# Tail of the routed MoE layer: per-tick schedule of the expert-output gathers, and the engine that applies the combine weights for the last dense quad

A Trainium2 kernel in raw Bass, reviewed for correctness before it was run.

## The reference

~~~python
import numpy as np
import jax
import jax.numpy as jnp
def _softmax(x, axis=-1):
    return jax.nn.softmax(x, axis=axis)
def _gelu(x):
    return jax.nn.gelu(x, approximate=True)
def _silu(x):
    return jax.nn.silu(x)
def _sigmoid(x):
    return jax.nn.sigmoid(x)
def _layernorm(x, axis=-1, eps=1e-05):
    m = jnp.mean(x, axis=axis, keepdims=True)
    v = jnp.var(x, axis=axis, keepdims=True)
    return (x - m) / jnp.sqrt(v + eps)
def _scatter_add(tgt, idx, src, axis=0):
    return tgt.at[idx].add(src)
def _segment_sum(src, seg, n):
    return jax.ops.segment_sum(src, seg, n)
kernel_name = 'mk_seq_postln_d2_jaxref_r8_69c835'
def setup_inputs(seed: int=0):
    np.random.seed(seed)
    _w = jnp.asarray
    def _L0_attn_setup():
        import jax, jax.numpy as jnp
        import numpy as np
        import math
        D_MODEL = 256
        N_HEADS = 16
        D_HEAD = 128
        BATCH = 2
        SEQ = 256
        key = jax.random.key(seed)
        ks = jax.random.split(key, 5)
        std = 0.02
        x = jax.random.normal(ks[0], (BATCH, SEQ, D_MODEL), dtype=jnp.float32)
        W_Q = std * jax.random.normal(ks[1], (N_HEADS, D_HEAD, D_MODEL), dtype=jnp.float32)
        W_K = std * jax.random.normal(ks[2], (N_HEADS, D_HEAD, D_MODEL), dtype=jnp.float32)
        W_V = std * jax.random.normal(ks[3], (N_HEADS, D_HEAD, D_MODEL), dtype=jnp.float32)
        W_O = std * jax.random.normal(ks[4], (N_HEADS, D_MODEL, D_HEAD), dtype=jnp.float32)
        return {'x': x, 'W_Q': W_Q, 'W_K': W_K, 'W_V': W_V, 'W_O': W_O}
    _L0_attn_in = _L0_attn_setup()
    def _L0_ffn_setup():
        import jax, jax.numpy as jnp
        import numpy as np
        HID = 256
        N_EXP = 32
        F_EXP = 96
        TOP_K = 6
        F_SH = 192
        B, S = (1, 128)
        key = jax.random.key(seed)
        ks = jax.random.split(key, 8)
        s = 0.02
        return {'hidden_states': jax.random.normal(ks[0], (B, S, HID), dtype=jnp.float32), 'gate_w': jax.random.normal(ks[1], (HID, N_EXP), dtype=jnp.float32) * s, 'wg': jax.random.normal(ks[2], (N_EXP, HID, F_EXP), dtype=jnp.float32) * s, 'wu': jax.random.normal(ks[3], (N_EXP, HID, F_EXP), dtype=jnp.float32) * s, 'wd': jax.random.normal(ks[4], (N_EXP, F_EXP, HID), dtype=jnp.float32) * s, 'sg': jax.random.normal(ks[5], (HID, F_SH), dtype=jnp.float32) * s, 'su': jax.random.normal(ks[6], (HID, F_SH), dtype=jnp.float32) * s, 'sd': jax.random.normal(ks[7], (F_SH, HID), dtype=jnp.float32) * s}
    _L0_ffn_in = _L0_ffn_setup()
    def _L1_attn_setup():
        import jax, jax.numpy as jnp
        import numpy as np
        B_, S, H = (2, 256, 256)
        E = 2 * H
        P = 64
        NH = E // P
        N = 64
        G = 1
        K = 4
        CS = 32
        CONV_DIM = E + 2 * G * N
        PROJ = E + CONV_DIM + NH
        EPS = 1e-06
        def segment_sum(a):
            l = a.shape[-1]
            a_exp = jnp.broadcast_to(a[..., None], (*a.shape, l))
            a_exp = jnp.where(jnp.tril(jnp.ones((l, l), bool), -1), a_exp, 0.0)
            s = jnp.cumsum(a_exp, axis=-2)
            return jnp.where(jnp.tril(jnp.ones((l, l), bool), 0), s, -jnp.inf)
        key = jax.random.key(seed)
        ks = jax.random.split(key, 8)
        s = 0.02
        return {'x': jax.random.normal(ks[0], (B_, S, H), jnp.float32), 'in_proj_w': jax.random.normal(ks[1], (PROJ, H), jnp.float32) * s, 'conv_w': jax.random.normal(ks[2], (CONV_DIM, K), jnp.float32) * s, 'conv_b': jnp.zeros((CONV_DIM,), jnp.float32), 'dt_bias': jax.random.uniform(ks[3], (NH,), jnp.float32, 0.0, 1.0), 'A_log': jnp.log(jax.random.uniform(ks[4], (NH,), jnp.float32, 1.0, 16.0)), 'D': jnp.ones((NH,), jnp.float32), 'norm_w': jnp.ones((E,), jnp.float32), 'out_proj_w': jax.random.normal(ks[5], (H, E), jnp.float32) * s}
    _L1_attn_in = _L1_attn_setup()
    def _L1_ffn_setup():
        import jax, jax.numpy as jnp
        import numpy as np
        H = 256
        I = 176
        E = 16
        G = 4
        TOPK_GROUP = 2
        K = 4
        SI = 2 * I
        SCALE = 1.0
        NORM = True
        B, S = (4, 64)
        def _swiglu(h):
            g, u = jnp.split(h, 2, axis=-1)
            return jax.nn.silu(g) * u
        def _combine_weights(xt, gate_w):
            T = xt.shape[0]
            scores = jax.nn.softmax(xt @ gate_w.T, axis=-1)
            group_scores = scores.reshape(T, G, E // G).max(axis=-1)
            _, gidx = jax.lax.top_k(group_scores, TOPK_GROUP)
            gmask = jnp.zeros((T, G), bool).at[jnp.arange(T)[:, None], gidx].set(True)
            emask = jnp.repeat(gmask, E // G, axis=1)
            masked = jnp.where(emask, scores, 0.0)
            w, eidx = jax.lax.top_k(masked, K)
            if NORM:
                w = w / (w.sum(-1, keepdims=True) + 1e-20)
            w = w * SCALE
            return jnp.zeros((T, E), xt.dtype).at[jnp.arange(T)[:, None], eidx].add(w)
        key = jax.random.key(seed)
        ks = jax.random.split(key, 6)
        sc = lambda fan_in: 1.0 / np.sqrt(fan_in)
        return {'x': jax.random.normal(ks[0], (B, S, H), jnp.float32), 'gate_w': jax.random.normal(ks[1], (E, H), jnp.float32) * sc(H), 'expert_up_w': jax.random.normal(ks[2], (E, 2 * I, H), jnp.float32) * sc(H), 'expert_down_w': jax.random.normal(ks[3], (E, H, I), jnp.float32) * sc(I), 'shared_up_w': jax.random.normal(ks[4], (2 * SI, H), jnp.float32) * sc(H), 'shared_down_w': jax.random.normal(ks[5], (H, SI), jnp.float32) * sc(SI)}
    _L1_ffn_in = _L1_ffn_setup()
    _d = {'L0_attn_x': _L0_attn_in['x'], 'L0_attn_W_Q': _L0_attn_in['W_Q'], 'L0_attn_W_K': _L0_attn_in['W_K'], 'L0_attn_W_V': _L0_attn_in['W_V'], 'L0_attn_W_O': _L0_attn_in['W_O'], 'L0_ffn_gate_w': _L0_ffn_in['gate_w'], 'L0_ffn_wg': _L0_ffn_in['wg'], 'L0_ffn_wu': _L0_ffn_in['wu'], 'L0_ffn_wd': _L0_ffn_in['wd'], 'L0_ffn_sg': _L0_ffn_in['sg'], 'L0_ffn_su': _L0_ffn_in['su'], 'L0_ffn_sd': _L0_ffn_in['sd'], 'L1_attn_in_proj_w': _L1_attn_in['in_proj_w'], 'L1_attn_conv_w': _L1_attn_in['conv_w'], 'L1_attn_conv_b': _L1_attn_in['conv_b'], 'L1_attn_dt_bias': _L1_attn_in['dt_bias'], 'L1_attn_A_log': _L1_attn_in['A_log'], 'L1_attn_D': _L1_attn_in['D'], 'L1_attn_norm_w': _L1_attn_in['norm_w'], 'L1_attn_out_proj_w': _L1_attn_in['out_proj_w'], 'L1_ffn_gate_w': _L1_ffn_in['gate_w'], 'L1_ffn_expert_up_w': _L1_ffn_in['expert_up_w'], 'L1_ffn_expert_down_w': _L1_ffn_in['expert_down_w'], 'L1_ffn_shared_up_w': _L1_ffn_in['shared_up_w'], 'L1_ffn_shared_down_w': _L1_ffn_in['shared_down_w']}
    _x0 = _d['L0_attn_x']
    _d['L0_attn_x'] = jax.random.normal(jax.random.fold_in(jax.random.key(seed), 1), (8, 256, 256), dtype=_x0.dtype)
    del _x0
    return _d
def reference(L0_attn_x, L0_attn_W_Q, L0_attn_W_K, L0_attn_W_V, L0_attn_W_O, L0_ffn_gate_w, L0_ffn_wg, L0_ffn_wu, L0_ffn_wd, L0_ffn_sg, L0_ffn_su, L0_ffn_sd, L1_attn_in_proj_w, L1_attn_conv_w, L1_attn_conv_b, L1_attn_dt_bias, L1_attn_A_log, L1_attn_D, L1_attn_norm_w, L1_attn_out_proj_w, L1_ffn_gate_w, L1_ffn_expert_up_w, L1_ffn_expert_down_w, L1_ffn_shared_up_w, L1_ffn_shared_down_w):
    def _L0_attn_ref(x, W_Q, W_K, W_V, W_O):
        import jax, jax.numpy as jnp
        import numpy as np
        import math
        D_MODEL = 256
        N_HEADS = 16
        D_HEAD = 128
        BATCH = 2
        SEQ = 256
        d_head = W_Q.shape[1]
        seq_len = x.shape[1]
        scale = 1.0 / math.sqrt(d_head)
        q = jnp.einsum('bsd,hed->bhse', x, W_Q)
        k = jnp.einsum('bsd,hed->bhse', x, W_K)
        v = jnp.einsum('bsd,hed->bhse', x, W_V)
        scores = jnp.einsum('bhse,bhme->bhsm', q, k) * scale
        causal = jnp.triu(jnp.ones((seq_len, seq_len), dtype=bool), k=1)
        scores = jnp.where(causal, jnp.float32(-1000000000.0), scores)
        pattern = jax.nn.softmax(scores, axis=-1)
        z = jnp.einsum('bhsm,bhme->bhse', pattern, v)
        out = jnp.einsum('bhse,hde->bsd', z, W_O)
        return out
    def _L0_ffn_ref(hidden_states, gate_w, wg, wu, wd, sg, su, sd):
        import jax, jax.numpy as jnp
        import numpy as np
        HID = 256
        N_EXP = 32
        F_EXP = 96
        TOP_K = 6
        F_SH = 192
        B, S = (1, 128)
        orig_shape = hidden_states.shape
        x = hidden_states.reshape(-1, HID)
        scores = jax.nn.sigmoid(x @ gate_w)
        topk_w, topk_i = jax.lax.top_k(scores, TOP_K)
        topk_w = topk_w / (jnp.sum(topk_w, axis=-1, keepdims=True) + 1e-20)
        combine = jnp.sum(jax.nn.one_hot(topk_i, N_EXP, dtype=topk_w.dtype) * topk_w[..., None], axis=1)
        g = jnp.einsum('td,edf->tef', x, wg)
        u = jnp.einsum('td,edf->tef', x, wu)
        act = jax.nn.silu(g) * u
        routed = jnp.einsum('tef,efd,te->td', act, wd, combine)
        routed = routed.reshape(orig_shape)
        shared = jax.nn.silu(hidden_states @ sg) * (hidden_states @ su) @ sd
        return routed + shared
    def _L1_attn_ref(x, in_proj_w, conv_w, conv_b, dt_bias, A_log, D, norm_w, out_proj_w):
        import jax, jax.numpy as jnp
        import numpy as np
        B_, S, H = (2, 256, 256)
        E = 2 * H
        P = 64
        NH = E // P
        N = 64
        G = 1
        K = 4
        CS = 32
        CONV_DIM = E + 2 * G * N
        PROJ = E + CONV_DIM + NH
        EPS = 1e-06
        def segment_sum(a):
            l = a.shape[-1]
            a_exp = jnp.broadcast_to(a[..., None], (*a.shape, l))
            a_exp = jnp.where(jnp.tril(jnp.ones((l, l), bool), -1), a_exp, 0.0)
            s = jnp.cumsum(a_exp, axis=-2)
            return jnp.where(jnp.tril(jnp.ones((l, l), bool), 0), s, -jnp.inf)
        b, s, _ = x.shape
        proj = x @ in_proj_w.T
        gate, hBC, dt = jnp.split(proj, [E, E + CONV_DIM], axis=-1)
        xp = jnp.pad(hBC, ((0, 0), (K - 1, 0), (0, 0)))
        conv = sum((xp[:, k:k + s, :] * conv_w[:, k] for k in range(K))) + conv_b
        hBC = jax.nn.silu(conv)
        h, Bm, Cm = jnp.split(hBC, [E, E + G * N], axis=-1)
        dt = jax.nn.softplus(dt + dt_bias)
        A = -jnp.exp(A_log)
        h = h.reshape(b, s, NH, P)
        Bm = jnp.tile(Bm.reshape(b, s, G, N), (1, 1, NH // G, 1))
        Cm = jnp.tile(Cm.reshape(b, s, G, N), (1, 1, NH // G, 1))
        pad = -s % CS
        D_res = D[:, None] * jnp.pad(h, ((0, 0), (0, pad), (0, 0), (0, 0)))
        h = h * dt[..., None]
        A_d = A * dt
        def chunk(t):
            t = jnp.pad(t, ((0, 0), (0, pad)) + ((0, 0),) * (t.ndim - 2))
            return t.reshape(b, -1, CS, *t.shape[2:])
        hc, Ac, Bc, Cc = (chunk(h), chunk(A_d), chunk(Bm), chunk(Cm))
        Ac = jnp.transpose(Ac, (0, 3, 1, 2))
        A_cs = jnp.cumsum(Ac, axis=-1)
        L = jnp.exp(segment_sum(Ac))
        Gm = jnp.einsum('bclhn,bcshn->bclsh', Cc, Bc)
        M = Gm * jnp.transpose(L, (0, 2, 3, 4, 1))
        Y_diag = jnp.einsum('bclsh,bcshp->bclhp', M, hc)
        decay = jnp.exp(A_cs[..., -1:] - A_cs)
        Bdec = Bc * jnp.transpose(decay, (0, 2, 3, 1))[..., None]
        states = jnp.einsum('bclhn,bclhp->bchpn', Bdec, hc)
        states = jnp.concatenate([jnp.zeros_like(states[:, :1]), states], axis=1)
        A_last = jnp.pad(A_cs[..., -1], ((0, 0), (0, 0), (1, 0)))
        dchunk = jnp.transpose(jnp.exp(segment_sum(A_last)), (0, 3, 2, 1))
        new_states = jnp.einsum('bzjh,bzhpn->bjhpn', dchunk, states)
        states = new_states[:, :-1]
        sdo = jnp.exp(A_cs)
        Y_off = jnp.einsum('bclhn,bchpn->bclhp', Cc, states) * jnp.transpose(sdo, (0, 2, 3, 1))[..., None]
        y = (Y_diag + Y_off).reshape(b, -1, NH, P) + D_res
        y = y[:, :s].reshape(b, s, E)
        yf = y * jax.nn.silu(gate)
        var = jnp.mean(yf * yf, axis=-1, keepdims=True)
        yn = norm_w * (yf * jax.lax.rsqrt(var + EPS))
        return yn @ out_proj_w.T
    def _L1_ffn_ref(x, gate_w, expert_up_w, expert_down_w, shared_up_w, shared_down_w):
        import jax, jax.numpy as jnp
        import numpy as np
        H = 256
        I = 176
        E = 16
        G = 4
        TOPK_GROUP = 2
        K = 4
        SI = 2 * I
        SCALE = 1.0
        NORM = True
        B, S = (4, 64)
        def _swiglu(h):
            g, u = jnp.split(h, 2, axis=-1)
            return jax.nn.silu(g) * u
        def _combine_weights(xt, gate_w):
            T = xt.shape[0]
            scores = jax.nn.softmax(xt @ gate_w.T, axis=-1)
            group_scores = scores.reshape(T, G, E // G).max(axis=-1)
            _, gidx = jax.lax.top_k(group_scores, TOPK_GROUP)
            gmask = jnp.zeros((T, G), bool).at[jnp.arange(T)[:, None], gidx].set(True)
            emask = jnp.repeat(gmask, E // G, axis=1)
            masked = jnp.where(emask, scores, 0.0)
            w, eidx = jax.lax.top_k(masked, K)
            if NORM:
                w = w / (w.sum(-1, keepdims=True) + 1e-20)
            w = w * SCALE
            return jnp.zeros((T, E), xt.dtype).at[jnp.arange(T)[:, None], eidx].add(w)
        Bq, Sq, _ = x.shape
        xt = x.reshape(-1, H)
        cw = _combine_weights(xt, gate_w)
        out = jnp.zeros_like(xt)
        for e in range(E):
            a = _swiglu(xt @ expert_up_w[e].T)
            out = out + cw[:, e:e + 1] * (a @ expert_down_w[e].T)
        out = out + _swiglu(xt @ shared_up_w.T) @ shared_down_w.T
        return out.reshape(Bq, Sq, H)
    x = L0_attn_x
    x = _layernorm(x + _L0_attn_ref(x, L0_attn_W_Q, L0_attn_W_K, L0_attn_W_V, L0_attn_W_O), axis=-1)
    x = _layernorm(x + _L0_ffn_ref(x, L0_ffn_gate_w, L0_ffn_wg, L0_ffn_wu, L0_ffn_wd, L0_ffn_sg, L0_ffn_su, L0_ffn_sd), axis=-1)
    x = _layernorm(x + _L1_attn_ref(x, L1_attn_in_proj_w, L1_attn_conv_w, L1_attn_conv_b, L1_attn_dt_bias, L1_attn_A_log, L1_attn_D, L1_attn_norm_w, L1_attn_out_proj_w), axis=-1)
    x = _layernorm(x + _L1_ffn_ref(x, L1_ffn_gate_w, L1_ffn_expert_up_w, L1_ffn_expert_down_w, L1_ffn_shared_up_w, L1_ffn_shared_down_w), axis=-1)
    return x
_drawn_inputs = setup_inputs
def setup_inputs(seed=0):
    import zlib
    import numpy as np
    out = dict(_drawn_inputs(seed))
    spreads = {'L1_attn_conv_b': (0.0, 0.1), 'L1_attn_D': (1.0, 0.2), 'L1_attn_norm_w': (1.0, 0.2)}
    factors = {'L0_attn_W_Q': 4.271,
     'L0_attn_W_K': 4.769,
     'L0_ffn_gate_w': 4.82,
     'L0_ffn_wg': 3.934,
     'L0_ffn_wu': 4.467,
     'L0_ffn_wd': 4.152,
     'L1_attn_dt_bias': 5.722,
     'L1_attn_A_log': 8.0}
    for name, (base, spread) in spreads.items():
        noise = np.random.default_rng([zlib.crc32(name.encode()), seed]).standard_normal(out[name].shape)
        drawn = base * np.exp(spread * noise) if base else spread * noise
        out[name] = jnp.asarray(drawn.astype(out[name].dtype))
    for name, factor in factors.items():
        out[name] = (out[name] * factor).astype(out[name].dtype)
    return out
~~~

## The kernel before

This version passed the check below.

Parts that the change does not touch are left out, as marked.

~~~python
from collections import namedtuple
from contextlib import ExitStack
import concourse.bass as bass
from concourse import mybir
F32 = mybir.dt.float32
F32R = mybir.dt.float32r
I32 = mybir.dt.int32
ALU = mybir.AluOpType
ACT = mybir.ActivationFunctionType
AX = mybir.AxisListType
P = 128
BATCH, SEQ, D = 8, 256, 256
T = BATCH * SEQ
TILES = T // P
DC = D // P
BANK = 512
LN_EPS = 1e-5
QUAD = 4
QUADS = TILES // QUAD
HEADS, DH = 16, 128
HG = 2
GROUPS = HEADS // HG
PAIRS = BATCH // 2
UNITS = PAIRS * HG * 2
JOBS = 2 * HG + 2
WQ, WK, WV, WO = 0, HG * DC * DH, 2 * HG * DC * DH, 3 * HG * DC * DH
WA = 3 * HG * DC * DH + HG * D
MASKED = -1e9 * DH ** 0.5
SCALE = DH ** -0.5
SEL = 40
OUT = -1e30
SENTINEL = -2e30
TAKEN = -3e30
L0 = dict(layer=0, experts=32, width=96, shared=192, top=6, rows=32, reuse=3)
L1 = dict(layer=1, experts=16, width=176, shared=352, top=4, groups=4, top_groups=2, rows=16, reuse=11)
LAYERS = L0, L1
for _l in LAYERS:
    _l["lead"] = -(-_l["shared"] // P)
    _l["tiles"] = _l["lead"] + _l["experts"] * _l["width"] // P
    _l["combs"] = _l["experts"] * _l["rows"] // P
E, NH, HP, NS, TAPS = 512, 8, 64, 64, 4
EJ = E // P
CJ = EJ + 1
PT = 2 * SEQ
SSM_EPS = 1e-6
ROW = 3 * P
TOP_BYTES = 32512
IN_JOBS = 10
PART = 256
IN_ITEM = L0["tiles"]
L1_ITEM = IN_ITEM + -(-IN_JOBS // 3)
SPLITS = 8
ITEMS = SPLITS * (GROUPS - 1)
assert L1_ITEM + L1["tiles"] <= ITEMS
LAG = 2
HALF = P // 2
ROUTED_QUADS = range(3)
def tiles_of(f, q):
    return f["lead"] if f is L1 and q in ROUTED_QUADS else f["tiles"]
STEP_LIST = [(f, q, j) for f in LAYERS for q in range(QUADS) for j in range(tiles_of(f, q))]
STEPS = len(STEP_LIST)
# ... lines 62 to 65 left out
def turn_no(f, q):
    return QUADS if f is L1 else q
def shared(s):
    f, _, j = step(s)
    return j < f["lead"]
def packed(s):
    f, _, j = step(s)
    return f["shared"] % P == HALF and j == f["shared"] // P
def ups(s):
    return sum(not packed(i) for i in range(s + 1))
def rows_of(s):
    return slice(HALF, P) if packed(s) else slice(0, P)
def combed(s):
    return sum(not shared(i) for i in range(s + 1))
def comb_blocks():
    for f in LAYERS:
        for q in range(QUADS):
            for m in range(f["combs"] if tiles_of(f, q) > f["lead"] else 0):
                s0 = first_step(f, q) + f["lead"] + m * f["reuse"]
                yield f, q, m, s0, s0 + f["reuse"] - 1
COMBS = list(comb_blocks())
def comb_block(s):
    f, q, j = step(s)
    return (QUADS * L0["combs"] if f is L1 else q * f["combs"]) + (j - f["lead"]) // f["reuse"]
def comb_landed(k):
    return sum(16 * (P // COMBS[i][0]["rows"]) for i in range(k % 2, k + 1, 2))
NORM0 = None, 1, 10, 19
ROUTED_TILES = QUAD * len(ROUTED_QUADS)
SLOT = L1["experts"]
TOP = L1["top"]
WIDTH = L1["width"]
PIECE = WIDTH // 2
BLOCK = 128
BLOCK_BITS = 7
REGION = ROUTED_TILES * P
BLOCKS = (REGION * TOP + SLOT * (BLOCK - 1)) // BLOCK
SPARE = BLOCKS - REGION * TOP // BLOCK
LAST_ROW = SLOT * REGION + (SPARE - 1) * BLOCK
UP = 2 * WIDTH
BW = DC * UP + 2 * D
ZERO_ROWS = 1280
ZEROED = 3
XS_ROWS = ZERO_ROWS * ZEROED * (GROUPS - 1)
assert LAST_ROW + BLOCK <= XS_ROWS and BLOCKS <= P
XB_RING, BW_RING, OUT_RING = 4, 4, 4
assert XB_RING == PAIRS
assert REGION == 3 * 512 and all(v * 171 >> 9 == v // 3 for v in range((LAST_ROW >> 9) + 1))
def region_of(row):
    return ((row >> 9) * 171) >> 9
Tick = namedtuple("Tick", "gate high down block")
BREAK = first_step(L1, len(ROUTED_QUADS))
PAUSES = 4
def dense_ticks(a, b):
    at = lambda s: s if a <= s < b else None
    return [Tick(at(s), at(s - 1), at(s - LAG), None) for s in range(a, b + LAG)]
TICKS = dense_ticks(0, BREAK) + [Tick(None, None, None, None)] * PAUSES + [Tick(None, None, None, n) for n in range(BLOCKS)] \
    + dense_ticks(BREAK, STEPS)
B0 = BREAK + LAG + PAUSES
K0 = B0 + BLOCKS
def tick_of(s):
    return s if s < BREAK else K0 + s - BREAK
QUAD_ROWS = QUAD * TOP
PAIRS_OF = QUAD_ROWS // 2
SCATTERED = {0: [74 + v for v in range(QUAD_ROWS)], 1: [94 + v for v in range(QUAD_ROWS)], 2: [BREAK - 2 + v // 3 for v in range(QUAD_ROWS)]}
UNITS_IN = 4
UNITS_OUT = PAIRS_OF * len(ROUTED_QUADS)
COMBINED = [K0 + 2 + 3 * u // 4 for u in range(UNITS_OUT)]
NORM3 = [COMBINED[PAIRS_OF * (q + 1) - 1] + 1 for q in ROUTED_QUADS]
STORED = [n + 3 for n in NORM3]
WEIGHED = {0: B0 + 12, 1: B0 + 18, 2: B0 + 24}
PAIR_SLOTS = 32
END = 54
FRONT = tuple(PAIR_SLOTS * p for p in range(PAIRS - 1))
MARKS = (-6, 28), (0, 33), (23, 54), (55, 80), (64, 85), (114, 110), (119, 112)
LAST_MARKS = (-9, 106), (-3, 109), (0, 112), (12, B0), (END, B0 + 55)
def ticks_of_slots(marks):
    at = {}
    for (v, n), (w, m) in zip(marks, marks[1:]):
        for g in range(v, w):
            at[g] = n + (g - v) * (m - n) // (w - v)
    return at
SLOTS_AT = {}
for _g, _i in sorted(ticks_of_slots(MARKS).items()):
    for _p, _front in enumerate(FRONT):
        SLOTS_AT.setdefault(_i, []).append((_p, _g - _front))
for _o, _i in sorted(ticks_of_slots(LAST_MARKS).items()):
    SLOTS_AT.setdefault(_i, []).append((PAIRS - 1, _o))
def norm_slot(p, c):
    return -3 if p in (0, PAIRS - 1) else -6 + 2 * c
def norm_slots(p):
    return range(norm_slot(p, 0) - 3, norm_slot(p, 0))
def slots_at(i):
    return [(p, o) for p, o in SLOTS_AT.get(i, ()) if norm_slots(p)[0] <= o < END]
def program(nc, x_rows, x_cols, attn_w, l0_gate, l1_gate, w_all, l1_w, ssm_cols, out_w, out):
    with ExitStack() as ctx:
        def sem(name):
            return ctx.enter_context(nc.semaphore(name))
        def dram(name, shape):
            return nc.dram_tensor(name, shape, F32, kind="Internal").ap()
# ... lines 165 to 194 left out
        psum = ctx.enter_context(nc.psum_tensor("psum", [P, 8, BANK], F32))
        x_loaded = sem("x_loaded")
        const_ready = sem("const_ready")
        ZEROS, TABLES, SENTINELS = 5, 11, 14
# ... lines 199 to 224 left out
        S_BANK, PT_BANK, Z_BANK, O_BANK, QKV_BANK = 0, 2, 3, 4, 6
# ... lines 226 to 243 left out
        low = Region(keep.at)
        gated, act_sb = low("gated", [P, 2, BANK]), low("act_sb", [P, 2, BANK])
        act_hi, act_lo = low("act_hi", [P, 2, BANK], F32R), low("act_lo", [P, 2, BANK], F32R)
        over = Region(keep.at)
# ... lines 248 to 258 left out
        GU_RING, D_RING = 3, 3
# ... lines 260 to 263 left out
        b_out = nc.alloc_sbuf_tensor_at("b_out", [P, OUT_RING, D], F32, offset=high.at)
        comb = high("comb", [P, 2, BANK])
        gate_w = [{n: high(f"l{i}_gate_{n}", [P, DC * f["experts"]], dt) for n, dt in (("raw", F32), ("hi", F32R), ("lo", F32R))}
                  for i, f in enumerate(LAYERS)]
# ... lines 268 to 279 left out
        IN_RING, DECAY_RING, MIXES = 3, 2, 3
# ... lines 281 to 320 left out
        d_loaded = [sem(f"d_loaded{i}") for i in range(D_RING)]
        comb_loaded = [sem(f"comb_loaded{i}") for i in range(2)]
        g_ready, u_ready, gated_ready, t_ready, comb_done = (sem(n) for n in ("g_ready", "u_ready", "gated_ready", "t_ready", "comb_done"))
        act_hi_ready, act_lo_ready, down_done, y_added = (sem(n) for n in ("act_hi_ready", "act_lo_ready", "down_done", "y_added"))
        xs_zeroed = sem("xs_zeroed")
        mask_ready, rank_ready, rank_read, placed, rows_known, weighed = (
            sem(n) for n in ("mask_ready", "rank_ready", "rank_read", "placed", "rows_known", "weighed"))
        COUNTS, TURNED_ROWS = len(ROUTED_QUADS) + 1, len(ROUTED_QUADS) + 2
        SUMS = len(ROUTED_QUADS) + 1
# ... lines 330 to 357 left out
        G_BANK, U_BANK, Y_BANK = 0, 1, 2
        TURN_BANK, GU_BANK, DOWN_BANK = 0, 1, 3
        A_BANK, B_BANK, C_BANK, D_BANK = 4, 5, 6, 7
        RANK_AT, COUNT_AT, ROWS_AT = P, 2 * P, 2 * P + SLOT
        LAST_UNIT = GROUPS * UNITS
        LAST_OUT = GROUPS * 2 * PAIRS
# ... lines 364 to 368 left out
        JOB_DT, JOB_BC, JOB_H, JOB_G = 0, 1, 2, 6
        CONV_OF = {JOB_BC: EJ, **{JOB_H + j: j for j in range(EJ)}}
# ... lines 371 to 407 left out
        def _(sp):
# ... lines 409 to 471 left out
            def comb_load(k):
                f, q, m, _, _ = COMBS[k]
                n = f["rows"]
                if k >= 2:
                    sp.wait_ge(comb_done, combed(COMBS[k - 2][4]))
                if k == QUADS * L0["combs"]:
                    blocks_stored(sp)
                sp.wait_ge(comb_stored, 16 * (turn_no(f, q) + 1))
                for e in range(P // n):
                    src = comb_dram[f["layer"]][m * (P // n) + e, q * BANK:(q + 1) * BANK]
                    sp.dma_start(comb[e * n:(e + 1) * n, k % 2, :], src.partition_broadcast(n)).then_inc(comb_loaded[k % 2], 16)
            def in_load(p, k):
                n = IN_JOBS * p + k
# ... lines 485 to 517 left out
            def weights_load(n):
                row = first_row_of(n)
                if n == 0:
                    sp.wait_ge(down_done, BREAK)
                wait(sp, b_down_done, n - BW_RING + 1)
                sp.dma_start(bw[:, n % BW_RING, 0:BW], l1_w[bass.ds(region_of(row), 1)].rearrange("a p w -> p (a w)")).then_inc(bw_loaded[n % BW_RING], 16)
# ... lines 524 to 540 left out
            for i, t in enumerate(TICKS):
                s = t.gate
                if t.block is not None:
                    n = t.block
                    if n + XB_RING < BLOCKS:
# ... lines 546 to 548 left out
                    if n >= 1:
                        block_store(n - 1)
                if i == K0 - 1:
                    block_store(BLOCKS - 1)
                if s is not None:
                    if s + 2 < STEPS:
                        gu_load(s + 2)
# ... lines 556 to 562 left out
                for p, o in slots_at(i):
# ... lines 564 to 573 left out
                    if o == 51 and p not in ROUTED_QUADS:
                        comb_store(L1, p)
                for k, (f, _, m, s0, _) in enumerate(COMBS):
                    if s == s0 - 2:
                        comb_load(k)
                if i == BREAK + LAG:
                    for n in range(BW_RING - 1):
                        weights_load(n)
# ... lines 582 to 590 left out
        def _(pool):
# ... lines 592 to 637 left out
            for i in range(2):
                pool.tensor_copy(gate_w[i]["hi"][:], gate_w[i]["raw"][:]).then_inc(gate_hi_done, 1)
                pool.wait_ge(gate_hi_done, i + 1)
                pool.tensor_tensor(gate_w[i]["lo"][:], gate_w[i]["raw"][:], gate_w[i]["hi"][:].bitcast(F32), ALU.subtract).then_inc(gate_split, 1)
            def combine(s):
                pool.wait_ge(t_ready, s + 1)
                pool.wait_ge(comb_loaded[comb_block(s) % 2], comb_landed(comb_block(s)))
                pool.tensor_tensor(act_sb[:, s % 2, :], act_sb[:, s % 2, :], comb[:, comb_block(s) % 2, :], ALU.mult).then_inc(comb_done, 1)
            def ssm_constants():
                pool.wait_ge(o_added, LAST_OUT)
# ... lines 648 to 651 left out
                pool.memset(ones_col[:], 1.0).then_inc(start_ready, 1)
            def out_low():
                pool.wait_ge(ow_hi_done, 1)
                pool.tensor_tensor(ow_lo[:], ow_raw[:], ow_hi[:].bitcast(F32), ALU.subtract).then_inc(ow_split, 1)
            def mixes(p, hd):
                g = NH * p + hd
                pool.wait_ge(since_ready, g + 1)
                pool.wait_ge(gram_copied, 2 * p + 2)
                pool.tensor_tensor(mix[:, g % MIXES], mix[:, g % MIXES], gram[:], ALU.mult).then_inc(mix_ready, 1)
            def square_add(p, j):
                pool.wait_ge(square_ready, EJ * p + j + 1)
                pool.tensor_tensor(square_sum[:], square_sum[:], square[:], ALU.add).then_inc(square_added, 1)
            def scatter(q, v):
                if q == 0 and v == 0:
                    pool.wait_ge(xs_zeroed, 16 * ZEROED * (GROUPS - 1))
                if v == 0:
                    pool.wait_ge(placed, q + 1)
                tile, k = QUAD * q + v // TOP, v % TOP
                pool.indirect_dma_start(xs, bass.IndirectOffsetOnAxis(ap=row_of[:, tile, k:k + 1], axis=0), x[:, tile, :], None) \
                    .then_inc(scattered[q], 16)
            def gather(u):
                if u == 0:
                    blocks_stored(pool)
                    pool.wait_ge(weighed, len(ROUTED_QUADS))
                wait(pool, combined, u - UNITS_IN + 1)
                tile, ks = unit_rows(u)
                for j, k in enumerate(ks):
                    pool.indirect_dma_start(og[:, u % UNITS_IN, j * D:(j + 1) * D], None, os, bass.IndirectOffsetOnAxis(ap=back_of[:, tile, k:k + 1], axis=0)) \
                        .then_inc(og_loaded[u % UNITS_IN], 16)
            for i, t in enumerate(TICKS):
                if t.gate is not None and t.gate < BREAK and not shared(t.gate):
                    combine(t.gate)
                for q in ROUTED_QUADS:
                    for v in range(QUAD_ROWS):
                        if i == SCATTERED[q][v]:
                            scatter(q, v)
                if t.gate == 4:
                    ssm_constants()
                if t.gate == 9:
                    out_low()
                for p, o in slots_at(i):
                    for hd in range(NH):
                        if o == 13 + 2 * hd:
                            mixes(p, hd)
                    for j in range(1, EJ):
                        if o == 20 + 4 * j:
                            square_add(p, j)
            for u in range(UNITS_OUT):
                gather(u)
        @block.scalar
        def _(act):
            def tokens_high(q):
                act.wait_ge(tokens_loaded[q], 16)
                act.activation(xT_hi[:, :, q * BANK:(q + 1) * BANK], xT_raw[:, :, q * BANK:(q + 1) * BANK],
                               ACT.Copy).then_inc(xT_hi_ready, 1)
            def high_part(g, part):
                if part == 0:
                    act.wait_ge(aw_loaded, 16 * g + 16)
                w = slice(part * WK, (part + 1) * WK)
                act.activation(aw_hi[:, w], aw_raw[:, w], ACT.Copy).then_inc(aw_hi_done, 1)
            def split_high(g, k):
                act.wait_ge(raw_loaded[k % 2], 16 * ((SPLITS // 2) * g + k // 2 + 1))
                wait(act, split_stored[k % 2], 16 * ((SPLITS // 2) * g + k // 2))
                act.activation(split_stage[:, k % 2, :, 0, :], raw_stage[:, k % 2, :].rearrange("p (j w) -> p j w", j=3), ACT.Copy).then_inc(split_hi, 1)
            def qkv_high(g, bp, j):
                n = g * (PAIRS * JOBS) + bp * JOBS + j
                act.wait_ge(qkv_ready, n + 1)
                bank = psum[:, QKV_BANK + j % 2, :]
                if j >= 2 * HG:
                    act.activation(v_hi[:, bp % 2, j - 2 * HG, :], bank[:, 0:HG * DH], ACT.Copy).then_inc(qkv_hi, 1)
                elif j % 2:
                    act.activation(kT_first[:, bp % 2, j // 2], token_tile(bank, 0), ACT.Copy)
                    act.activation(kT_hi[:, bp % 2, j // 2, :], bank, ACT.Copy).then_inc(qkv_hi, 1)
                else:
                    act.activation(qT_hi[:, bp % 2, j // 2], token_tile(bank, 1), ACT.Copy).then_inc(qkv_hi, 1)
            def ln_high(n, q, c):
                act.wait_ge(lnT_ready[n], 2 * q + c + 1)
                act.activation(xT_hi[:, c, q * BANK:(q + 1) * BANK], psum[:, norm_banks(n, q)[c], :], ACT.Copy).then_inc(lnT_hi[n], 1)
            def gate_logits_copy(f, q):
# ... lines 731 to 744 left out
            def group(g, next_group, split, norm):
                for i, jobs, more_jobs, u_s, u_t, u_v, u_o in attn_schedule(next_group):
# ... lines 747 to 749 left out
                    if 10 <= i < 13 and next_group:
                        act.wait_ge(qkv_ready, (g + 1) * (PAIRS * JOBS) - (3, 2, 0)[i - 10])
                        high_part(g + 1, i - 10)
                    if u_s is not None:
                        u = u_s
                        act.wait_ge(s_masked, g * UNITS + u + 1)
# ... lines 756 to 761 left out
                    for bp, j in jobs:
                        qkv_high(g, bp, j)
                    if u_t is not None:
                        u = u_t
                        act.wait_ge(pT_ready, g * UNITS + u + 1)
                        act.activation(pT_last[:, u % 2, :], psum[:, PT_BANK, 2 * P:3 * P], ACT.Copy)
                        act.activation(pT_hi[:, u % 2, :], psum[:, PT_BANK, 0:2 * P], ACT.Copy).then_inc(pT_hi_ready, 1)
                    if u_v is not None:
                        u = u_v
                        act.wait_ge(z_ready, g * UNITS + u + 1)
# ... lines 772 to 793 left out
            group(GROUPS - 1, False, False, True)
            def gate(s):
                act.wait_ge(g_ready, s + 1)
                wait(act, t_ready, s - 1)
                to = rows_of(s)
                act.activation(gated[to, s % 2, :], psum[0:to.stop - to.start, G_BANK, :], ACT.Silu).then_inc(gated_ready, 1)
            def high(s):
                if shared(s):
                    act.wait_ge(t_ready, s + 1)
                else:
                    act.wait_ge(comb_done, combed(s))
                wait(act, down_done, s - 1)
                act.activation(act_hi[rows_of(s), s % 2, :], act_sb[rows_of(s), s % 2, :], ACT.Copy).then_inc(act_hi_ready, 1)
            def out_high():
                act.wait_ge(ow_scaled, EJ)
# ... lines 809 to 867 left out
            for i, t in enumerate(TICKS):
                if t.block == 0:
                    act.wait_ge(down_done, BREAK)
                    block_turned(0)
                    block_turned(1)
                    block_gate(0)
                if t.block is not None:
                    n = t.block
                    if n + 2 < BLOCKS:
# ... lines 877 to 879 left out
                    block_copy(n)
                if t.gate == BREAK:
                    act.wait_ge(b_down_done, BLOCKS)
                if t.gate is not None:
                    gate(t.gate)
                if t.high is not None:
                    high(t.high)
                if t.gate == 8:
                    out_high()
                if t.gate == 14:
                    a_column()
                for q in range(1, QUADS):
# ... lines 892 to 899 left out
                for p, o in slots_at(i):
# ... lines 901 to 926 left out
                    if o == 44:
                        gate_logits_copy(L1, p)
                    if o == 47:
                        gate_score(L1, p)
        @block.vector
        def _(dve):
# ... lines 933 to 1012 left out
            def gate_choose(f, q):
# ... lines 1014 to 1026 left out
                chained(last)
                if f is L1 and q in ROUTED_QUADS:
                    tiles, to = slice(QUAD * q, QUAD * (q + 1)), share[:, QUAD * q:QUAD * (q + 1), :]
                    chained(dve.tensor_scalar(mask[:, tiles, :], chosen[:, :, 0:e], TAKEN, None, ALU.is_equal))
# ... lines 1031 to 1051 left out
            def group(g, next_group, norm):
                for i, jobs, more_jobs, u_s, u_t, u_v, u_o in attn_schedule(next_group):
                    if u_s is not None:
                        u = u_s
                        if u >= 2:
# ... lines 1057 to 1070 left out
                    for bp, j in jobs:
                        qkv_low(g, bp, j)
                    if u_t is not None:
                        u = u_t
                        dve.wait_ge(pT_hi_ready, g * UNITS + u + 1)
                        dve.tensor_tensor(pT_lo[:, u % 2, :], psum[:, PT_BANK, 0:2 * P], pT_hi[:, u % 2, :].bitcast(F32),
                                          ALU.subtract).then_inc(pT_lo_ready, 1)
                    if u_v is not None:
                        u = u_v
                        dve.wait_ge(z_hi_ready, g * UNITS + u + 1)
                        dve.tensor_tensor(zT_lo[:, u % 2, :], psum[:, Z_BANK, 0:SEQ], zT_hi[:, u % 2, :].bitcast(F32),
                                          ALU.subtract).then_inc(z_lo_ready, 1)
                    for bp, j in more_jobs:
                        qkv_low(g, bp, j)
                    if u_o is not None and unit(u_o)[1] == HG - 1:
                        bp, _, b = unit(u_o)
                        dve.wait_ge(o_ready, g * (2 * PAIRS) + 2 * bp + b + 1)
# ... lines 1088 to 1150 left out
                chained(last)
                dve.tensor_scalar(back_of[:, tiles, 0:TOP], places[:, tiles, 0:TOP], -1.0, None, ALU.add)
            def weights_of(q):
                tiles = slice(QUAD * q, QUAD * (q + 1))
                for i in range(QUAD):
                    u = QUAD * q + i
                    last = dve.tensor_tensor(hits[:, i], place[:, u, :].rearrange("p (a e) -> p a e", a=1).to_broadcast([P, TOP, SLOT]),
                                             per_row(places[:, u, 0:TOP]).to_broadcast([P, TOP, SLOT]), ALU.is_equal)
                chained(last)
                for i in range(QUAD):
                    u = QUAD * q + i
                    last = dve.tensor_tensor(hits[:, i], hits[:, i], share[:, u, :].rearrange("p (a e) -> p a e", a=1).to_broadcast([P, TOP, SLOT]), ALU.mult)
                chained(last)
                dve.tensor_reduce(mix_of[:, tiles, 0:TOP], hits[:], AX.X, ALU.add).then_inc(weighed, 1)
                dve.wait_ge(weighed, q + 1)
            def combine_rows(u):
                tile, ks = unit_rows(u)
                to = x[:, tile, :]
                dve.wait_ge(og_loaded[u % UNITS_IN], 32 * (u // UNITS_IN + 1))
                for j, k in enumerate(ks):
                    ins = dve.scalar_tensor_tensor(to, og[:, u % UNITS_IN, j * D:(j + 1) * D], mix_of[:, tile, k:k + 1], to, ALU.mult, ALU.add)
                    if j == 0:
                        chained(ins)
                ins.then_inc(combined, 1)
                dve.wait_ge(combined, u + 1)
            def block_act(n):
                h = slice(0, PIECE)
                dve.wait_ge(b_gated_ready, n + 1)
                wait(dve, b_down_done, n - 1)
                dve.tensor_tensor(b_act[h, n % 2, :], psum[h, gu_bank(n), 2 * BLOCK:4 * BLOCK], b_gated[h, n % 2, :], ALU.mult).then_inc(bt_ready, 1)
            def combine(s):
                if s == BREAK + L1["lead"]:
                    dve.wait_ge(comb_done, combed(BREAK))
                dve.wait_ge(t_ready, s + 1)
                dve.wait_ge(comb_loaded[comb_block(s) % 2], comb_landed(comb_block(s)))
                dve.tensor_tensor(act_sb[:, s % 2, :], act_sb[:, s % 2, :], comb[:, comb_block(s) % 2, :], ALU.mult).then_inc(comb_done, 1)
            def activate(s):
                if not packed(s):
                    dve.wait_ge(u_ready, ups(s))
                dve.wait_ge(gated_ready, s + 1)
                wait(dve, act_lo_ready, s - 1)
                r = rows_of(s)
                dve.tensor_tensor(act_sb[r, s % 2, :], psum[r, G_BANK if packed(s) else U_BANK, :], gated[r, s % 2, :], ALU.mult).then_inc(t_ready, 1)
            def low_half(s):
                dve.wait_ge(act_hi_ready, s + 1)
                wait(dve, down_done, s - 1)
                r = rows_of(s)
                dve.tensor_tensor(act_lo[r, s % 2, :], act_sb[r, s % 2, :], act_hi[r, s % 2, :].bitcast(F32), ALU.subtract).then_inc(act_lo_ready, 1)
            def add_down(s):
                f, q, _ = step(s)
                dve.wait_ge(down_done, s + 1)
                if f is L1 and q in ROUTED_QUADS:
                    dve.wait_ge(scattered[q], 16 * QUAD_ROWS)
                for b in range(2):
                    two = x[:, QUAD * q + 2 * b:QUAD * q + 2 * b + 2, :]
                    dve.tensor_tensor(two, psum[:, Y_BANK + b, :].rearrange("p (i d) -> p i d", i=2), two, ALU.add).then_inc(y_added, 1)
            def out_scale():
                dve.wait_ge(cols_loaded, 2 * 16)
                for j in range(EJ):
                    dve.tensor_scalar(ow_raw[:, j, :], ow_raw[:, j, :], norm_col(j), None, ALU.mult).then_inc(ow_scaled, 1)
            def steps_dt(p):
                dve.wait_ge(proj_ready, IN_JOBS * p + JOB_DT + 1)
                wait(dve, dtT_ready, p)
                wait(dve, decay_ready, p)
                dve.tensor_scalar(dt[:], psum[0:NH, proj_bank(JOB_DT), :], dt_bias, None, ALU.add).then_inc(dt_read, 1)
                dve.wait_ge(dt_read, p + 1)
# ... lines 1217 to 1257 left out
                dve.scalar_tensor_tensor(y[:], conv[:, w, :], skip_col(w), psum[:, C_BANK, :], ALU.mult, ALU.add).then_inc(y_skip_ready, 1)
                dve.wait_ge(y_skip_ready, n + 1)
                dve.wait_ge(silu_gate_ready, n + 1)
                dve.tensor_tensor(y[:], y[:], silu_gate[:], ALU.mult).then_inc(y_ready, 1)
            def y_low(p, j):
                dve.wait_ge(y_hi_ready, EJ * p + j + 1)
                wait(dve, out_ready, 2 * p)
                dve.tensor_tensor(y_lo[:, j, :], y[:], y_hi[:, j, :].bitcast(F32), ALU.subtract).then_inc(y_lo_ready, 1)
            def out_scales(p):
                dve.wait_ge(sum_ready, p + 1)
                ins = dve.tensor_scalar(mean_sq[:], psum[:, C_BANK, 0:4], 1.0 / E, SSM_EPS, ALU.mult, ALU.add)
                ins.then_inc(mean_ready, 1)
                dve.wait_ge(mean_ready, p + 1)
                inverse_root(rms[:], mean_sq[:], rms_tmp[:])
            def out_add(p, b):
                dve.wait_ge(out_ready, 2 * p + b + 1)
                for i in range(2):
                    t = 2 * b + i
                    dve.scalar_tensor_tensor(x[:, QUAD * p + t, :], psum[:, (D_BANK, C_BANK)[b], i * D:(i + 1) * D], rms[:, t:t + 1],
                                             x[:, QUAD * p + t, :], ALU.mult, ALU.add).then_inc(out_added, 1)
            for i, t in enumerate(TICKS):
                if t.block == 0:
                    add_down(BREAK - 1)
                    block_act(0)
                if t.block is not None and t.block + 1 < BLOCKS:
                    block_act(t.block + 1)
                if t.gate == BREAK:
                    dve.wait_ge(b_down_done, BLOCKS)
                if t.gate is not None:
                    activate(t.gate)
                    if t.gate >= BREAK and not shared(t.gate):
                        combine(t.gate)
                if t.high is not None:
                    low_half(t.high)
                if t.down is not None and t.down != BREAK - 1 and (t.down + 1 == STEPS or step(t.down + 1)[2] == 0):
                    add_down(t.down)
                if t.gate == 6:
                    out_scale()
                if t.gate == 15:
                    dve.wait_ge(a_exp, 1)
                    dve.tensor_scalar(a_col[0:NH, :], a_col[0:NH, :], -1.0, None, ALU.mult).then_inc(a_ready, 1)
                for u in range(UNITS_OUT):
                    if i == COMBINED[u]:
                        combine_rows(u)
                for q in range(1, QUADS):
                    o = i - NORM0[q]
                    if o == 0:
                        ln_stats(q, o_added, (GROUPS - 1) * 2 * PAIRS + 2 * q + 2)
                    if o == 1:
                        ln_root(q)
                    if o == 2:
                        ln_rows(0, q)
                    if o == 4:
                        for c in range(DC):
                            ln_low(0, q, c)
                    if o == 9:
                        gate_read(L0, q)
                        gate_choose(L0, q)
                    if o == 11:
                        gate_copy(L0, q)
                for q in ROUTED_QUADS:
                    o = i - WEIGHED[q]
# ... lines 1320 to 1323 left out
                for p, o in slots_at(i):
# ... lines 1325 to 1338 left out
                    if o == 46:
                        gate_read(L1, p)
                        gate_groups(L1)
                    if o == 48:
                        gate_choose(L1, p)
                    if o == 50:
                        if p in ROUTED_QUADS:
                            rows_placed(p)
                        else:
                            gate_copy(L1, p)
                    if p == ROUTED_QUADS[-1]:
                        if o == 51:
# ... lines 1351 to 1395 left out
        def _(pe):
# ... lines 1397 to 1500 left out
            def group(g, next_group, norm):
                for i, jobs, more_jobs, u_s, u_t, u_v, u_o in attn_schedule(next_group):
                    if u_s is not None:
                        scores(g, u_s)
                    for bp, j in jobs:
                        qkv_job(g, bp, j)
                    if u_t is not None:
                        transposes(g, u_t)
                    if u_v is not None:
                        values(g, u_v)
                    for bp, j in more_jobs:
                        qkv_job(g, bp, j)
                    if u_o is not None:
                        output(g, u_o)
                    if norm and i == 13:
# ... lines 1516 to 1531 left out
            def gate_up(s):
# ... lines 1533 to 1539 left out
                if s and packed(s - 1):
                    pe.wait_ge(t_ready, s)
                for i, bank, ready in ((0, G_BANK, g_ready), (1, U_BANK, u_ready))[:1 if packed(s) else 2]:
                    if i:
                        wait(pe, t_ready, s)
                    pairs = []
                    for c in range(DC):
# ... lines 1547 to 1653 left out
            for i, t in enumerate(TICKS):
                if t.block == 0:
                    pe.wait_ge(gated_ready, BREAK)
                    pe.wait_ge(t_ready, BREAK)
                    pe.wait_ge(y_added, 2 * (QUADS + len(ROUTED_QUADS)))
                    block_turn(0)
                    block_turn(1)
                    block_gate_up(0)
                if t.block is not None:
                    n = t.block
                    if n + 2 < BLOCKS:
# ... lines 1665 to 1667 left out
                    block_down(n)
                if t.gate == BREAK:
                    pe.wait_ge(xbT_ready, BLOCKS)
                    pe.wait_ge(bt_ready, BLOCKS)
                if t.gate is not None:
                    gate_up(t.gate)
                if t.down == BREAK:
                    pe.wait_ge(b_copied, BLOCKS)
                if t.down is not None:
                    down(t.down)
                for q in range(1, QUADS):
# ... lines 1679 to 1690 left out
                for p, o in slots_at(i):
# ... lines 1692 to 1756 left out
                    if o == 43:
                        gate_logits(L1, p)
                    if o == 45:
                        gate_logits_turn(L1, p)
                    if o == 49:
                        pe.wait_ge(logit_read, QUADS + p + 1)
                        if p in ROUTED_QUADS:
                            rank(p)
                        else:
                            gate_turn(L1, p)
                    if o == 49 and p == ROUTED_QUADS[-1]:
                        count()
                    if o == 52 and p == ROUTED_QUADS[-1]:
                        rows_turn()
def lay_out(inputs):
# ... lines 1772 to 1780 left out
    def hidden_order(f):
        order = np.full((f["tiles"], P), f["hidden"])
        order[:f["lead"]].reshape(-1)[:f["shared"]] = np.arange(f["shared"])
        p = np.arange(P)
        for j in range(f["tiles"] - f["lead"]):
            m, r = divmod(j, f["reuse"])
            order[f["lead"] + j] = f["shared"] + (m * (P // f["rows"]) + p // f["rows"]) * f["width"] + r * f["rows"] + p % f["rows"]
        return order
    def hidden_tiles(gate, up, down, f):
        f = dict(f, hidden=f["shared"] + f["experts"] * f["width"])
        order, n = hidden_order(f), f["tiles"]
        gate, up = (np.pad(w, ((0, 0), (0, 1)))[:, order] for w in (gate, up))
        down = np.pad(down, ((0, 1), (0, 0)))[order]
        if f["shared"] % P == HALF:
            j = f["shared"] // P
            gate[:, j, HALF:] = up[:, j, :HALF]
            down[j, HALF:] = down[j, :HALF]
# ... lines 1798 to 1833 left out
def kernel(**inputs):
# ... lines 1835 to 1838 left out
    aps = {n: nc.dram_tensor(n, v.shape, mybir.dt.from_np(v.dtype), kind="ExternalInput").ap() for n, v in arrays.items()}
    out = nc.dram_tensor("out", (T, D), F32, kind="ExternalOutput").ap()
# ... lines 1841 to 1844 left out
~~~

## The change

The change spreads the 24 gathers of routed expert output over the ticks of the last dense quad, one per tick from `K0`. Each vector-engine `combine_rows` follows its gather by two ticks. With the pool engine no longer holding all gathers to the end of its program, it can also take back the combine-weight multiply for the last quad's expert tiles, as it already does for layer 0. That relieves the vector engine in the tail and leaves `comb_done` with a single producer.

~~~diff
--- before.py
+++ after.py
@@ -128,9 +128,10 @@
 PAIRS_OF = QUAD_ROWS // 2
 SCATTERED = {0: [74 + v for v in range(QUAD_ROWS)], 1: [94 + v for v in range(QUAD_ROWS)], 2: [BREAK - 2 + v // 3 for v in range(QUAD_ROWS)]}
 UNITS_IN = 4
 UNITS_OUT = PAIRS_OF * len(ROUTED_QUADS)
-COMBINED = [K0 + 2 + 3 * u // 4 for u in range(UNITS_OUT)]
+GATHERED = [K0 + u for u in range(UNITS_OUT)]
+COMBINED = [n + 2 for n in GATHERED]
 NORM3 = [COMBINED[PAIRS_OF * (q + 1) - 1] + 1 for q in ROUTED_QUADS]
 STORED = [n + 3 for n in NORM3]
 WEIGHED = {0: B0 + 12, 1: B0 + 18, 2: B0 + 24}
 PAIR_SLOTS = 32
@@ -678,10 +679,13 @@
                 for j, k in enumerate(ks):
                     pool.indirect_dma_start(og[:, u % UNITS_IN, j * D:(j + 1) * D], None, os, bass.IndirectOffsetOnAxis(ap=back_of[:, tile, k:k + 1], axis=0)) \
                         .then_inc(og_loaded[u % UNITS_IN], 16)
             for i, t in enumerate(TICKS):
-                if t.gate is not None and t.gate < BREAK and not shared(t.gate):
+                if t.gate is not None and not shared(t.gate):
                     combine(t.gate)
+                for u in range(UNITS_OUT):
+                    if i == GATHERED[u]:
+                        gather(u)
                 for q in ROUTED_QUADS:
                     for v in range(QUAD_ROWS):
                         if i == SCATTERED[q][v]:
                             scatter(q, v)
@@ -695,10 +699,8 @@
                             mixes(p, hd)
                     for j in range(1, EJ):
                         if o == 20 + 4 * j:
                             square_add(p, j)
-            for u in range(UNITS_OUT):
-                gather(u)
         @block.scalar
         def _(act):
             def tokens_high(q):
                 act.wait_ge(tokens_loaded[q], 16)
@@ -1177,14 +1179,8 @@
                 h = slice(0, PIECE)
                 dve.wait_ge(b_gated_ready, n + 1)
                 wait(dve, b_down_done, n - 1)
                 dve.tensor_tensor(b_act[h, n % 2, :], psum[h, gu_bank(n), 2 * BLOCK:4 * BLOCK], b_gated[h, n % 2, :], ALU.mult).then_inc(bt_ready, 1)
-            def combine(s):
-                if s == BREAK + L1["lead"]:
-                    dve.wait_ge(comb_done, combed(BREAK))
-                dve.wait_ge(t_ready, s + 1)
-                dve.wait_ge(comb_loaded[comb_block(s) % 2], comb_landed(comb_block(s)))
-                dve.tensor_tensor(act_sb[:, s % 2, :], act_sb[:, s % 2, :], comb[:, comb_block(s) % 2, :], ALU.mult).then_inc(comb_done, 1)
             def activate(s):
                 if not packed(s):
                     dve.wait_ge(u_ready, ups(s))
                 dve.wait_ge(gated_ready, s + 1)
@@ -1284,10 +1280,8 @@
                 if t.gate == BREAK:
                     dve.wait_ge(b_down_done, BLOCKS)
                 if t.gate is not None:
                     activate(t.gate)
-                    if t.gate >= BREAK and not shared(t.gate):
-                        combine(t.gate)
                 if t.high is not None:
                     low_half(t.high)
                 if t.down is not None and t.down != BREAK - 1 and (t.down + 1 == STEPS or step(t.down + 1)[2] == 0):
                     add_down(t.down)
~~~

## The check

The check is the build for the chip, then a run in the instruction-level simulator with its race detector on. The run must end, and the outputs must be finite and agree with the reference within bounds. The ways it can end:

A. it passes
B. a data race: two accesses to the same memory (SBUF, PSUM or DRAM) that nothing orders, a PSUM bank conflict among them
C. a semaphore race: a wait that different increments can meet, or an increment or clear that is not ordered with a wait and can change what the wait sees
D. deadlock or hang: instructions wait on each other for ever, whether the build finds the cycle, the simulator stops, or the run times out
E. NaN or inf turns up in an output or on the way
F. wrong values: finite, but they differ from the reference by more than the check allows
G. a read of memory that was never written or still holds another tile's data, or an access out of bounds
H. the build refuses the kernel: no space, an operand or instruction that the hardware rules do not allow, or a check of the builder such as low-precision accumulation
I. the chip stops the program with an error

## The review, before the run

**Tick numbers.** `L0` has 26 tiles and `L1` has 25, of which 3 are lead tiles. `BREAK` = 4·26 + 3·3 = 113 and `STEPS` = 138. `BLOCKS` = (6144 + 2032)//128 = 63, `B0` = 119 and `K0` = 182. `TICKS` has 115 + 4 + 63 + 27 = 209 entries, so `i` runs from 0 to 208. `UNITS_OUT` is 24.

**Combine on the pool engine (safe).**
- Steps 116 to 137 now run `combine` on pool at ticks 185 to 206.
- It waits for `t_ready >= s + 1`, so it follows the vector engine's write of `act_sb`.
- `high(s)` waits for `comb_done >= combed(s)`, `low_half(s)` waits for `act_hi_ready`, and the next `activate` on that slot waits for `act_lo_ready`. This is the chain layer 0 already used.
- `comb_done` now has one producer, so dropping the wait on `combed(BREAK)` is sound.

**`comb` ring (safe).** Blocks 32 and 33 use `comb_landed` as before. `comb_load(32)` still calls `blocks_stored(sp)` before it writes over bytes shared with `b_out`.

**Stale block buffers under `act_sb` (safe).** Pool touches a slot only after `activate`, which follows the vector engine's `b_down_done` wait at `BREAK`.

**Gathers (safe).**
- `gather(0)` still waits for all block stores and for `weighed >= 3`. The last block store is issued on SP at tick 181.
- Each unit adds 2·16 to its ring semaphore, and `combine_rows` waits for `32 * (u // UNITS_IN + 1)`.
- The Trainium skill page "DMA: Bandwidth & Descriptors" says only the full count of 16 per DMA means the data has landed, and this wait asks for that.

**Cycle between pool and vector (none found).** At tick 182+u pool runs `combine(113+u)` for a routed step, then `gather(u)`. The gather needs `combined >= u-3`, which the vector engine reaches at tick 180+u. `combine` needs `activate` at tick 182+u. `combine_rows(u)` at tick 184+u needs only earlier pool work.

**Schedule derived from `COMBINED` (least trusted).** `NORM3` and `STORED` are not edited but depend on it.

| | Before | After |
|---|---|---|
| last `COMBINED` | 182+2+17 = 201 | 182+23+2 = 207 |
| `NORM3` | 190, 196, 202 | 192, 200, 208 |
| `STORED` | 193, 199, 205 | 195, 203, 211 |

The last tick is 208, so `STORED[2]` = 211 lies past the end of the loop. No visible loop runs beyond `enumerate(TICKS)`, and `TICKS` was not lengthened. If SP tests `i == STORED[q]`, as the other tick tables are tested, it never issues the store of routed quad 2.

The normalisation is at risk too. `NORM0` spreads `ln_stats`, `ln_root` and `ln_rows` over offsets 0, 1 and 2, and `STORED = n + 3` suggests the same shape for `NORM3`. With `NORM3[2]` = 208 only offset 0 would run, and the rows of quad 2 would never be scaled.

The old tables ended three ticks before the last tick, so the earlier version needed no code to drain leftovers. The consumers of `NORM3` and `STORED` are not shown, so such code cannot be ruled out.

**How it would show.** Counted semaphores probably turn the missing work into a hang. A final SP wait for four quad stores would see three. A store of quad 3 that waits for the cumulative count of normalised rows would be short by one quad. If neither count exists, 512 rows of `out` stay unwritten and the output holds NaN.

**Shapes, dtypes and numerics.** The multiply is the same fp32 `tensor_tensor` on the same SBUF operands. No PSUM operand moves to pool. SBUF allocation is unchanged.

Chances: A 14%, B 4%, C 2%, D 56%, E 16%, F 3%, G 4%, H 1%, I 0%.

Forecast: D

## The result

The version deadlocked.

~~~text
DeadlockException: Deadlock detected!
simulate(): machine quiescent with 5 timeline(s) still parked — deadlock:
  core 0 I-18739: parked on SemWait { wait: SyncWait { sync_type: semaphore, id: 97, ant_name: Some("barrier_Pool_Activation_PE_DVE_SP_release"), wait_mode: sem_ge_imm, wait_value: Some(1), wait_reg: None }, receive_overhead_ns: 4 }
  core 0 I-18741: parked on SemWait { wait: SyncWait { sync_type: semaphore, id: 97, ant_name: Some("barrier_Pool_Activation_PE_DVE_SP_release"), wait_mode: sem_ge_imm, wait_value: Some(1), wait_reg: None }, receive_overhead_ns: 12 }
  core 0 I-18743: parked on SemWait { wait: SyncWait { sync_type: semaphore, id: 97, ant_name: Some("barrier_Pool_Activation_PE_DVE_SP_release"), wait_mode: sem_ge_imm, wait_value: Some(1), wait_reg: None }, receive_overhead_ns: 11 }
  core 0 I-18747: parked on SemWait { wait: SyncWait { sync_type: semaphore, id: 96, ant_name: Some("barrier_Pool_Activation_PE_DVE_SP_gather"), wait_mode: sem_ge_imm, wait_value: Some(4), wait_reg: None }, receive_overhead_ns: 8 }
  core 0 I-2650: parked on SemWait { wait: SyncWait { sync_type: semaphore, id: 183, ant_name: Some("ln_done3"), wait_mode: sem_ge_imm, wait_value: Some(4), wait_reg: None }, receive_overhead_ns: 0 }
  The program has branches, so an instruction said to be still to come may never run.
  Core 0: SP is stuck at I-2650 (DMACopy, kernel.py:506): ln_done3 (Sem183) is 3 and must be >= 4. Everything found on this core that adds to it has run; DVE I-10210 (TensorScalarPtr, kernel.py:979) is the last in program order.
  Core 0: ACT is stuck at I-18739 (EventSemaphore, just after kernel.py:808): barrier_Pool_Activation_PE_DVE_SP_release (Sem97) is 0 and must be >= 1. PL I-18748 (EventSemaphore) would add 4, but comes 1 instruction after I-18747, where PL is stuck.
  Core 0: DVE is stuck at I-18743 (EventSemaphore, just after kernel.py:979): barrier_Pool_Activation_PE_DVE_SP_release (Sem97) is 0 and must be >= 1. PL I-18748 (EventSemaphore) would add 4, but comes 1 instruction after I-18747, where PL is stuck.
  Core 0: PL is stuck at I-18747 (EventSemaphore, just after kernel.py:646): barrier_Pool_Activation_PE_DVE_SP_gather (Sem96) is 3 and must be >= 4. SP I-18744 (Drain, just after kernel.py:506) would add 1, but comes 2 instructions after I-2650, where SP is stuck.
  Core 0: PE is stuck at I-18741 (EventSemaphore, just after kernel.py:374): barrier_Pool_Activation_PE_DVE_SP_release (Sem97) is 0 and must be >= 1. PL I-18748 (EventSemaphore) would add 4, but comes 1 instruction after I-18747, where PL is stuck.
~~~

## The repair

A later version passed the same check. Against the failing version:

~~~diff
--- before.py
+++ after.py
@@ -123,19 +123,19 @@
 B0 = BREAK + LAG + PAUSES
 K0 = B0 + BLOCKS
 def tick_of(s):
     return s if s < BREAK else K0 + s - BREAK
 QUAD_ROWS = QUAD * TOP
 PAIRS_OF = QUAD_ROWS // 2
 SCATTERED = {0: [74 + v for v in range(QUAD_ROWS)], 1: [94 + v for v in range(QUAD_ROWS)], 2: [BREAK - 2 + v // 3 for v in range(QUAD_ROWS)]}
 UNITS_IN = 4
 UNITS_OUT = PAIRS_OF * len(ROUTED_QUADS)
-GATHERED = [K0 + u for u in range(UNITS_OUT)]
+GATHERED = [K0 + 5 * u // 6 for u in range(UNITS_OUT)]
 COMBINED = [n + 2 for n in GATHERED]
 NORM3 = [COMBINED[PAIRS_OF * (q + 1) - 1] + 1 for q in ROUTED_QUADS]
 STORED = [n + 3 for n in NORM3]
 WEIGHED = {0: B0 + 12, 1: B0 + 18, 2: B0 + 24}
 PAIR_SLOTS = 32
 END = 54
 FRONT = tuple(PAIR_SLOTS * p for p in range(PAIRS - 1))
 MARKS = (-6, 28), (0, 33), (23, 54), (55, 80), (64, 85), (114, 110), (119, 112)
 LAST_MARKS = (-9, 106), (-3, 109), (0, 112), (12, B0), (END, B0 + 55)
~~~

## Why

**The fault.** Two lines of the change set the schedule:

`GATHERED = [K0 + u for u in range(UNITS_OUT)]`
`COMBINED = [n + 2 for n in GATHERED]`

`NORM3` and `STORED` are unchanged but are computed from `COMBINED`. With `K0` = 182 and 24 units, the last gather is at tick 205 and the last `combine_rows` at 207. That puts `NORM3[2]` at 208 and `STORED[2]` at 211. `TICKS` has 115 + 4 + 63 + 27 = 209 entries, so `enumerate(TICKS)` ends at 208. Work that these loops match to a tick past 208 is never emitted, and the build raised no objection.

**How the message comes about.** The norm of layer 0 is spread over offsets from its table entry: `ln_stats` at 0, `ln_root` at 1, `ln_rows` at 2. If `NORM3` is used the same way in the lines left out, routed quad 2 gets its statistics at tick 208. Its `ln_rows` would fall at 210, which does not exist. `ln_done3` then counts three quads instead of four.

The tool output agrees: "ln_done3 (Sem183) is 3 and must be >= 4. Everything found on this core that adds to it has run". No engine holds the increment back, because the instruction that would add it is not in the program.

In code order, the vector engine's last `ln_done3` increment (I-10210, kernel.py:979) has run, and the engine is parked at the end barrier just after that line. SP is at the `DMACopy` I-2650, two instructions before its own end drain, and waits for the fourth increment. The scalar, tensor and vector engines wait for the barrier release. Pool gathers the barrier and waits for SP. These four waits are only consequences.

SP's place near its end suggests that the starved copy is the store of dense quad 3, waiting for the cumulative count. The store of quad 2 at tick 211 would itself be missing.

**The repair.** Only one line changes: `GATHERED = [K0 + 5 * u // 6 for u in range(UNITS_OUT)]`. The derived tables become:

| | Failing | Repaired |
|---|---|---|
| last `GATHERED` | 205 | 201 |
| last `COMBINED` | 207 | 203 |
| `NORM3` | 192, 200, 208 | 190, 197, 204 |
| `STORED` | 195, 203, 211 | 193, 200, 207 |

Offset 2 of the last norm now falls at 206 and the last store at 207, both inside the loop, so the missing instructions exist again. This cures the fault: no wait was removed or lowered. One tick of margin is left, and nothing shown asserts it.

The ring still works at the faster pace. `gather(u)` needs `combine_rows(u - 4)`, whose tick is at least one before that of `gather(u)`.

**What has nothing to do with it.** The move of `combine` to pool and the gather loop inside pool's tick loop stay in the passing version. The two-tick gap to `combine_rows` stays too, though it counts in the last tick.

**What is not settled.** The consumers of `NORM3` and `STORED`, and the code around kernel.py:506 and 979, are left out. That the missing increment is quad 2's `ln_rows`, and that the waiting copy is quad 3's store, is therefore inferred from the arithmetic and the positions.

## On a chip

Yes: SP would wait for a fourth increment of `ln_done3` that no instruction in the program makes, so the kernel would hang there too until the execution timeout. This rests on the tool message and on the Trainium skill's "Debugging Trainium Hangs", which lists unsatisfiable semaphore waits as a cause of kernel hangs; a chip run is not shown.

## The review in hindsight

The forecast was right, and the step that decided it was following `COMBINED` into two lines that the diff leaves alone. The review computed "`STORED[2]` = 211 lies past the end of the loop" and "With `NORM3[2]` = 208 only offset 0 would run". The repair edits the one line from which these numbers follow.

It also described the form of the hang: "A store of quad 3 that waits for the cumulative count of normalised rows would be short by one quad." That fits `ln_done3` at 3 against 4. Its other candidate, a final SP wait for the quad stores, is not where SP stopped.

It closed the more conspicuous parts of the diff, the pool combine and the gather ring, with semaphore counts and tick numbers, and the repair leaves both in place.

## What to carry to other kernels

When a schedule table is edited, recompute every table derived from it, and compare its largest entry plus the largest offset used with the last trip of the loop that consumes it. Work matched by a test such as `i == COMBINED[u]` vanishes silently when its tick lies beyond the loop, and the first symptom may be another engine waiting on a count that is one short. When a tool says that every adder of a semaphore has run, look first for an instruction that was never emitted, or for a wait count that is too high, rather than for a cycle.
